# A change to a kernel

A Trainium2 kernel in Tile for eight cores. Each change is traced through the code before it is run; then its result is given, and at the end why.

## The inputs

From the reference program:

~~~python
kernel_name = 'mk_adj_resnorm_d4_adj_r2_62e921'
~~~

The reference program's inputs, by name, type and shape, before any split over the cores:

~~~text
x: bfloat16 [64, 128, 128]
adj: bfloat16 [64, 128, 128]
L0_gnn_Wq: bfloat16 [128, 128]
L0_gnn_Wk: bfloat16 [128, 128]
L0_gnn_Wv: bfloat16 [128, 128]
L1_gnn_W_l: bfloat16 [128, 128]
L1_gnn_W_r: bfloat16 [128, 128]
L1_gnn_w_attn: bfloat16 [16]
L2_gnn_W1: bfloat16 [256, 128]
L2_gnn_b1: bfloat16 [128]
L2_gnn_W2: bfloat16 [128, 128]
L2_gnn_b2: bfloat16 [128]
L2_gnn_gamma: bfloat16 [128]
L2_gnn_beta: bfloat16 [128]
L3_gnn_weight: bfloat16 [128, 128]
L3_gnn_bias: bfloat16 [128]
~~~

## The kernel

This version passes the check below.

~~~python
import numpy as np
import concourse.bass as bass
from concourse import mybir
from concourse.libnrt import PhysicalAddress, get_dma_mask_from_physical, logical_to_physical_core_id
FP32 = mybir.dt.float32
BF16 = mybir.dt.bfloat16
FP16 = mybir.dt.float16
AF = mybir.ActivationFunctionType
ALU = mybir.AluOpType
AX = mybir.AxisListType
G = 8
P = 128
NCH = 10
E = NCH * P
PIECES = [(0, 512), (512, 512), (1024, 256)]
BIG = -1.0e30
EPS = 1e-5
SLOPE = 0.2
def input_shard_spec():
    ax = ("core_a", "core_b", "hbm")
    return {"x": (ax, None, None), "adj": (ax, None, None)}
def kernel(tc, ins, outs):
    nc = tc.nc
    out = outs[0]
    nc.scalar.preload_act_table_set("natural_log_exp_and_others")
    with (
        tc.sbuf_pool(name="const", bufs=1) as cp,
        tc.sbuf_pool(name="keep", bufs=1) as kp,
        tc.psum_pool(name="pzx", bufs=2) as pzx,
        tc.psum_pool(name="pzy", bufs=1) as pzy,
        tc.psum_pool(name="pss", bufs=1) as pss,
        tc.psum_pool(name="pmy", bufs=2) as pmy,
    ):
      x4 = kp.tile([P, G, P], BF16, name="x4")
      with tc.sbuf_pool(name="work", bufs=2) as wp, tc.sbuf_pool(name="big", bufs=1) as bp, tc.sbuf_pool(name="w3", bufs=3) as w3, tc.sbuf_pool(name="w4", bufs=4) as w4:
        X = kp.tile([P, G, P], BF16, name="X")
        A = kp.tile([P, G, P], BF16, name="A")
        adj = ins["adj"].rearrange("g i j -> i g j")
        xin = ins["x"].rearrange("g n h -> n g h")
        def load(name, shape, src, eng):
            t = cp.tile(shape, BF16, name=name)
            eng.dma_start(out=t[:], in_=src)
            return t
        nc.sync.dma_start(out=A[:, 0:4, :], in_=adj[:, 0:4, :])
        nc.scalar.dma_start(out=X[:, 0:4, :], in_=xin[:, 0:4, :])
        Wq = load("Wq", [P, P], ins["L0_gnn_Wq"][:, :], nc.sync)
        Wk = load("Wk", [P, P], ins["L0_gnn_Wk"][:, :], nc.scalar)
        Wv = load("Wv", [P, P], ins["L0_gnn_Wv"][:, :], nc.sync)
        nc.sync.dma_start(out=A[:, 4:8, :], in_=adj[:, 4:8, :])
        nc.scalar.dma_start(out=X[:, 4:8, :], in_=xin[:, 4:8, :])
        Wl = load("Wl", [P, P], ins["L1_gnn_W_l"][:, :], nc.sync)
        Wr = load("Wr", [P, P], ins["L1_gnn_W_r"][:, :], nc.sync)
        rows = cp.tile([1, 6, P], BF16, name="rows")
        nc.sync.dma_start(out=rows[:, 5, 0:16], in_=ins["L1_gnn_w_attn"][:].unsqueeze(0))
        W1 = load("W1", [P, 2, P], ins["L2_gnn_W1"].rearrange("(a h) k -> h a k", a=2), nc.sync)
        W2 = load("W2", [P, P], ins["L2_gnn_W2"][:, :], nc.sync)
        for k, nm in enumerate(["L2_gnn_b1", "L2_gnn_b2", "L2_gnn_gamma", "L2_gnn_beta", "L3_gnn_bias"]):
            nc.sync.dma_start(out=rows[:, k, :], in_=ins[nm][:].unsqueeze(0))
        W3 = load("W3", [P, P], ins["L3_gnn_weight"][:, :], nc.sync)
        ones = cp.tile([P, P], BF16, name="ones")
        nc.vector.memset(ones[:], 1.0)
        ident = cp.tile([P, P], BF16, name="ident")
        nc.gpsimd.affine_select(out=ident[:], in_=ones[:], pattern=[[-1, P]], compare_op=ALU.is_equal, fill=0.0, base=0, channel_multiplier=1)
        U = cp.tile([P, P], BF16, name="U")
        nc.gpsimd.affine_select(out=U[:], in_=ones[:], pattern=[[1, P]], compare_op=ALU.is_gt, fill=0.0, base=0, channel_multiplier=-1)
        iota = cp.tile([P, E + 2], FP16, name="iota")
        nc.gpsimd.iota(iota[:], pattern=[[1, E + 2]], base=0, channel_multiplier=0, allow_small_or_imprecise_dtypes=True)
        icol = cp.tile([P, 1], BF16, name="icol")
        nc.gpsimd.iota(icol[:], pattern=[[1, 1]], base=1, channel_multiplier=1, allow_small_or_imprecise_dtypes=True)
        blk = cp.tile([P, 32], BF16, name="blk")
        nc.gpsimd.affine_select(out=blk[:], in_=ones[:, 0:32], pattern=[[-16, 32]], compare_op=ALU.is_ge, fill=0.0, base=0, channel_multiplier=1)
        nc.gpsimd.affine_select(out=blk[:], in_=blk[:], pattern=[[16, 32]], compare_op=ALU.is_ge, fill=0.0, base=15, channel_multiplier=-1)
        epsc = cp.tile([P, 1], FP32, name="epsc")
        nc.vector.memset(epsc[:], EPS)
        one_c = cp.tile([P, 1], FP32, name="one_c")
        nc.vector.memset(one_c[:], 1.0)
        ones16 = cp.tile([P, 1], BF16, name="ones16")
        nc.vector.memset(ones16[:], 1.0)
        C = cp.tile([P, P], BF16, name="C")
        nc.vector.tensor_scalar(out=C[:], in0=ident[:], scalar1=-1.0 / P, scalar2=None, op0=ALU.add)
        icolp = cp.tile([P, 32], BF16, name="icolp")
        icoln = cp.tile([P, 32], BF16, name="icoln")
        def mm(o, l, r, start=True, stop=True, **kw):
            nc.tensor.matmul(o, lhsT=l, rhs=r, start=start, stop=stop, **kw)
        Mqk = cp.tile([P, P], BF16, name="Mqk")
        WvTC = cp.tile([P, P], BF16, name="WvTC")
        WlrT = cp.tile([P, 2, P], BF16, name="WlrT")
        colsf = cp.tile([P, 8], FP32, name="colsf")
        W2c = cp.tile([P, P], BF16, name="W2c")
        W3c = cp.tile([P, P], BF16, name="W3c")
        gC = cp.tile([P, P], BF16, name="gC")
        b2c = cp.tile([P, 1], FP32, name="b2c")
        bg = cp.tile([P, 2], BF16, name="bg")
        rows2 = cp.tile([2, P], BF16, name="rows2")
        biasC = cp.tile([1, P], BF16, name="biasC")
        b1row = cp.tile([1, 2, P], BF16, name="b1row")
        wblk = cp.tile([P, 32], BF16, name="wblk")
        wblk8 = cp.tile([P, 32], BF16, name="wblk8")
        Wsl = cp.tile([P, 32], BF16, name="Wsl")
        def prep0():
            wps = pzy.tile([P, 512], FP32, name="zy")
            mm(wps[:, 0:128], Wq[:], Wk[:])
            nc.scalar.copy(out=Mqk[:], in_=wps[:, 0:128])
            mm(wps[:, 128:256], Wv[:], C[:])
            nc.scalar.copy(out=WvTC[:], in_=wps[:, 128:256])
        def prep1():
            wps = pzy.tile([P, 512], FP32, name="zy")
            mm(wps[:, 0:128], Wl[:], ident[:])
            mm(wps[:, 128:256], Wr[:], ident[:])
            nc.scalar.copy(out=WlrT[:].rearrange("p a b -> p (a b)"), in_=wps[:, 0:256])
            nc.gpsimd.tensor_copy(out=icolp[:], in_=icol[:].to_broadcast([P, 32]))
            nc.gpsimd.tensor_scalar(out=icoln[:], in0=icolp[:], scalar1=-1.0, scalar2=None, op0=ALU.mult)
            wex = cp.tile([1, 8, 16], BF16, name="wex")
            nc.gpsimd.tensor_copy(out=wex[:], in_=rows[:, 5, 0:16].unsqueeze(1).to_broadcast([1, 8, 16]))
            mm(wps[:, 256:257], wex[:].rearrange("o h f -> o (h f)"), ones[0:1, 0:1])
            nc.vector.tensor_copy(out=colsf[:, 5:6], in_=wps[:, 256:257])
            nc.vector.tensor_scalar(out=wblk[:], in0=blk[:], scalar1=colsf[:, 5:6], scalar2=None, op0=ALU.mult)
            nc.vector.tensor_scalar(out=wblk8[:], in0=wblk[:], scalar1=1.0 - SLOPE, scalar2=None, op0=ALU.mult)
            mm(wps[:, 288:320], Wl[:], wblk[:])
            nc.vector.tensor_scalar(out=Wsl[:], in0=wps[:, 288:320], scalar1=SLOPE, scalar2=None, op0=ALU.mult)
        def prep2():
            for src, dst in ((W2, W2c), (W3, W3c)):
                m = cp.tile([P, 1], FP32, name="wm")
                nc.vector.tensor_reduce(out=m[:], in_=src[:], axis=AX.X, op=ALU.add)
                nc.vector.tensor_scalar(out=m[:], in0=m[:], scalar1=1.0 / P, scalar2=None, op0=ALU.mult)
                nc.vector.tensor_scalar(out=dst[:], in0=src[:], scalar1=m[:], scalar2=None, op0=ALU.subtract)
            rps = pzy.tile([P, 512], FP32, name="zy")
            for k in (1, 2, 3):
                mm(rps[:, 300 + k : 301 + k], rows[:, k, :], ones[0:1, 0:1])
            nc.vector.tensor_copy(out=colsf[:, 1:4], in_=rps[:, 301:304])
            cb = cp.tile([P, 2], BF16, name="cb")
            nc.vector.tensor_copy(out=cb[:, 0:1], in_=rps[:, 301:302])
            mm(rps[:, 308:309], rows[:, 4, :], ones[0:1, 0:1])
            nc.vector.tensor_copy(out=cb[:, 1:2], in_=rps[:, 308:309])
            nc.vector.tensor_scalar(out=gC[:], in0=C[:], scalar1=colsf[:, 2:3], scalar2=None, op0=ALU.mult)
            mm(rps[:, 310:311], C[:], cb[:, 0:1])
            nc.vector.tensor_copy(out=b2c[:], in_=rps[:, 310:311])
            nc.vector.tensor_copy(out=bg[:, 0:1], in_=colsf[:, 3:4])
            nc.vector.tensor_tensor(out=bg[:, 1:2], in0=b2c[:], in1=colsf[:, 2:3], op=ALU.mult)
            mm(rps[0:2, 0:128], bg[:], C[:])
            nc.vector.tensor_copy(out=rows2[:], in_=rps[0:2, 0:128])
            mm(rps[0:1, 128:256], cb[:, 1:2], C[:])
            nc.vector.tensor_copy(out=biasC[:], in_=rps[0:1, 128:256])
            nc.vector.memset(b1row[:], 0.0)
            nc.vector.tensor_copy(out=b1row[:, 0, :], in_=rows[:, 0, :])
        deg = cp.tile([P, G], FP32, name="deg")
        degb = cp.tile([P, G], BF16, name="degb")
        lo = cp.tile([P, G], FP32, name="lo")
        hi = cp.tile([P, G], FP32, name="hi")
        him1 = cp.tile([P, G], FP32, name="him1")
        half = cp.tile([P, G], FP32, name="half")
        nmid = cp.tile([P, G], FP32, name="nmid")
        dn = cp.tile([P, G], FP32, name="dn")
        R = kp.tile([P, G, P], FP16, name="R")
        x1 = kp.tile([P, G, P], BF16, name="x1")
        x2 = kp.tile([P, G, P], BF16, name="x2")
        x3 = kp.tile([P, G, P], BF16, name="x3")
        AnT = kp.tile([P, G, P], BF16, name="AnT")
        SI, SJ, SIT = [None] * G, [None] * G, [None] * G
        scale = float(P) ** -0.5
        def zx(shape=(P, 4, P), dt=FP32):
            return pzx.tile(list(shape), dt, name="zx")
        def zy(shape=(P, 4, P), dt=FP32):
            return pzy.tile(list(shape), dt, name="zy")
        def sct(i, n):
            return pss.tile([P, n], FP32, name=f"sc{i}")
        def sm(shape, dt=FP32):
            return pmy.tile(list(shape), dt, name="my")
        def flat(ap):
            return ap.rearrange("p a b -> p (a b)")
        def evac(eng, o, i):
            if eng == "act":
                nc.scalar.copy(out=o, in_=i)
            else:
                nc.vector.tensor_copy(out=o, in_=i)
        def rsqrt_act(t, src, n, bias):
            nc.scalar.activation(out=t, in_=src, func=AF.Ln, bias=bias, scale=1.0 / n)
            nc.scalar.activation(out=t, in_=t, func=AF.Exp, scale=-0.5)
        def ln_graph(y, dst):
            sq = wp.tile([P, P], BF16, name="sq")
            ss = w4.tile([P, 1], FP32, name="ss")
            nc.scalar.activation(out=sq[:], in_=y, func=AF.Square, accum_out=ss[:])
            rsqrt_act(ss[:], ss[:], P, epsc[:])
            nc.vector.tensor_scalar(out=dst, in0=y, scalar1=ss[:], scalar2=None, op0=ALU.mult)
        def transpose4(src, name, m):
            ps = m([P, 4, P], BF16)
            for k in range(4):
                nc.tensor.transpose(ps[:, k, :], src[:, k, :], ident[:])
            t = wp.tile([P, 4, P], BF16, name=name)
            evac("act", t[:], ps[:])
            return t
        def degrees(q):
            s = slice(4 * q, 4 * q + 4)
            nc.vector.tensor_reduce(out=deg[:, s], in_=A[:, s, :], axis=AX.X, op=ALU.add)
            nc.vector.tensor_copy(out=degb[:, s], in_=deg[:, s])
            lops = zy([P, 4])
            mm(lops[:, 0:4], U[:], degb[:, s])
            nc.vector.tensor_copy(out=lo[:, s], in_=lops[:, 0:4])
            nc.vector.tensor_tensor(out=hi[:, s], in0=lo[:, s], in1=deg[:, s], op=ALU.add)
            nc.vector.tensor_scalar(out=him1[:, s], in0=hi[:, s], scalar1=-1.0, scalar2=None, op0=ALU.add)
            if True:
                nc.vector.tensor_scalar(out=half[:, s], in0=deg[:, s], scalar1=0.5, scalar2=None, op0=ALU.mult)
                nc.vector.scalar_tensor_tensor(out=nmid[:, s], in0=lo[:, s], scalar=-1.0, in1=half[:, s], op0=ALU.mult, op1=ALU.subtract)
                nc.vector.tensor_scalar(out=nmid[:, s], in0=nmid[:, s], scalar1=0.5, scalar2=None, op0=ALU.add)
            nc.scalar.activation(out=dn[:, s], in_=deg[:, s], func=AF.Ln, bias=one_c[:], scale=1.0)
            nc.scalar.activation(out=dn[:, s], in_=dn[:, s], func=AF.Exp, scale=-0.5)
        def structure(g, z):
            t = wp.tile([P, E], FP16, name="sit_t")
            si = kp.tile([P, E], BF16, name=f"SI{g}")
            nc.scalar.activation(out=t[:], in_=iota[:, 0:E], func=AF.Abs, bias=nmid[:, g : g + 1])
            nc.vector.tensor_scalar(out=si[:], in0=t[:], scalar1=half[:, g : g + 1], scalar2=None, op0=ALU.is_lt)
            cum = wp.tile([P, P], FP16, name="cum")
            nc.vector.tensor_tensor_scan(out=cum[:], data0=A[:, g, :], data1=A[:, g, :], initial=lo[:, g : g + 1], op0=ALU.add, op1=ALU.bypass)
            nc.vector.tensor_tensor(out=R[:, g, :], in0=cum[:], in1=A[:, g, :], op=ALU.mult)
            ie = pss.tile([P, NCH], FP32, name=f"sc{g % 3}") if g < 4 else sm([P, NCH])
            for c in range(NCH):
                mm(ie[:, c : c + 1], si[:, c * P : (c + 1) * P], icol[:])
            ies = kp.tile([P, NCH], FP32, name=f"ies{g}")
            nc.scalar.copy(out=ies[:], in_=ie[:, 0:NCH])
            sit = kp.tile([P, NCH, P], BF16, name=f"SIT{g}")
            for c in range(NCH):
                nc.gpsimd.tensor_scalar(out=sit[:, c, :], in0=iota[:, 1 : P + 1], scalar1=ies[:, c : c + 1], scalar2=None, op0=ALU.is_equal)
            yield
            sj = kp.tile([P, E], BF16, name=f"SJ{g}")
            for (o, w) in PIECES:
                ps = flat(z()[:])
                mm(ps[:, 0:w], R[:, g, :], si[:, o : o + w])
                nc.vector.tensor_tensor(out=sj[:, o : o + w], in0=ps[:, 0:w], in1=iota[:, o + 1 : o + w + 1], op=ALU.is_equal)
                yield
            SI[g], SJ[g], SIT[g] = si, sj, sit
        def layer0(q, z, m):
            g0 = 4 * q
            mbias = wp.tile([P, 4, P], BF16, name="mbias")
            nc.vector.tensor_scalar(out=mbias[:], in0=A[:, g0 : g0 + 4, :], scalar1=0.0, scalar2=BIG, op0=ALU.is_equal, op1=ALU.mult)
            xT = transpose4(X[:, g0 : g0 + 4, :], "xT", m)
            yield
            tps = z()
            mm(flat(tps[:]), Mqk[:], flat(xT[:]))
            TT = wp.tile([P, 4, P], BF16, name="TT")
            evac("act", TT[:], tps[:])
            yield
            lps = z()
            for k in range(4):
                mm(lps[:, k, :], TT[:, k, :], xT[:, k, :])
            em = wp.tile([P, 4, P], FP32, name="em")
            nc.vector.scalar_tensor_tensor(out=em[:], in0=lps[:], scalar=scale, in1=mbias[:], op0=ALU.mult, op1=ALU.add)
            mx = wp.tile([P, 4], FP32, name="mx")
            nc.vector.tensor_reduce(out=mx[:], in_=em[:], axis=AX.X, op=ALU.max, negate=True)
            yield
            pe = wp.tile([P, 4, P], BF16, name="pe")
            sm = wp.tile([P, 4], FP32, name="sm")
            for k in range(4):
                nc.scalar.activation(out=pe[:, k, :], in_=em[:, k, :], func=AF.Exp, bias=mx[:, k : k + 1], accum_out=sm[:, k : k + 1])
            nc.vector.reciprocal(out=sm[:], in_=sm[:])
            yield
            pr = wp.tile([P, 4, P], BF16, name="pr")
            for k in range(4):
                nc.vector.scalar_tensor_tensor(out=pr[:, k, :], in0=pe[:, k, :], scalar=sm[:, k : k + 1], in1=A[:, g0 + k, :], op0=ALU.mult, op1=ALU.add)
            yield
            pT = transpose4(pr, "pT", m)
            yield
            px = z()
            for k in range(4):
                mm(px[:, k, :], X[:, g0 + k, :], pT[:, k, :])
            pxT = wp.tile([P, 4, P], BF16, name="pxT")
            evac("act", pxT[:], px[:])
            yield
            y = z()
            for k in range(4):
                mm(y[:, k, :], pxT[:, k, :], WvTC[:], True, False)
                mm(y[:, k, :], xT[:, k, :], C[:], False, True)
            sq = wp.tile([P, P], BF16, name="sq")
            ss = wp.tile([P, 4], FP32, name="ss0")
            for k in range(4):
                nc.scalar.activation(out=sq[:], in_=y[:, k, :], func=AF.Square, accum_out=ss[:, k : k + 1])
            rsqrt_act(ss[:], ss[:], P, epsc[:])
            for k in range(4):
                nc.vector.tensor_scalar(out=x1[:, g0 + k, :], in0=y[:, k, :], scalar1=ss[:, k : k + 1], scalar2=None, op0=ALU.mult)
            yield
        GLR, PEXP = {}, {}
        def layer1_scores(q, z_, m):
            g0 = 4 * q
            xT = transpose4(x1[:, g0 : g0 + 4, :], "x1T", m)
            yield
            Glr = wp.tile([P, 4, 2, P], BF16, name="Glr")
            for k2 in range(2):
                ps = z_((P, 2, 2, P))
                for k in range(2):
                    mm(flat(ps[:, k]), xT[:, 2 * k2 + k, :], flat(WlrT[:]))
                evac("act", Glr[:, 2 * k2 : 2 * k2 + 2], ps[:])
                yield
            GLR[q] = Glr
            sl_ps = m([P, 4, 32])
            for k in range(4):
                mm(sl_ps[:, k, :], xT[:, k, :], Wsl[:])
            sl = wp.tile([P, 4, 32], BF16, name="sl")
            evac("act", sl[:], sl_ps[:])
            reset = bp.tile([P, E + 1], BF16, name="reset")
            nc.gpsimd.memset(reset[:, 0:1], 0.0)
            nc.gpsimd.memset(reset[:, E : E + 1], 0.0)
            scs = [sct(i, 512) for i in range(3)]
            for (o, w), ps in zip([(1, 512), (513, 512), (1025, 255)], scs):
                for k in range(4):
                    mm(ps[32 * k : 32 * k + 32, 0:w], icolp[:], SI[g0 + k][:, o : o + w], True, False, tile_position=(0, 32 * k))
                for k in range(4):
                    mm(ps[32 * k : 32 * k + 32, 0:w], icoln[:], SI[g0 + k][:, o - 1 : o + w - 1], False, True, tile_position=(0, 32 * k))
                nc.vector.tensor_scalar(out=reset[:, o : o + w], in0=ps[:, 0:w], scalar1=0.0, scalar2=BIG, op0=ALU.not_equal, op1=ALU.mult)
                yield
            mrun = bp.tile([P, E], FP32, name="mrun")
            def score(p, lz):
                (o, w), sc = PIECES[p], scs[p]
                for k in range(4):
                    mm(sc[32 * k : 32 * k + 32, 0:w], sl[:, k, :], SJ[g0 + k][:, o : o + w], True, False, tile_position=(0, 32 * k))
                for k in range(4):
                    mm(sc[32 * k : 32 * k + 32, 0:w], wblk8[:], lz[:, k, 0:w], False, True, tile_position=(0, 32 * k))
                init = -1.0e30 if o == 0 else mrun[:, o - 1 : o]
                nc.vector.tensor_tensor_scan(out=mrun[:, o : o + w], data0=reset[:, o : o + w], data1=sc[:, 0:w], initial=init, op0=ALU.add, op1=ALU.max)
            pend = None
            for p, (o, w) in enumerate(PIECES):
                lz = wp.tile([P, 4, 512], BF16, name="lz")
                for k in range(4):
                    g = g0 + k
                    z = flat(z_()[:])
                    mm(z[:, 0:w], Glr[:, k, 1, :], SI[g][:, o : o + w], True, False)
                    mm(z[:, 0:w], Glr[:, k, 0, :], SJ[g][:, o : o + w], False, True)
                    nc.scalar.activation(out=lz[:, k, 0:w], in_=z[:, 0:w], func=AF.Relu)
                    if k == 1 and pend:
                        score(*pend)
                    yield
                pend = (p, lz)
            score(*pend)
            yield
            nc.vector.tensor_tensor_scan(out=mrun[:, ::-1], data0=reset[:, E:0:-1], data1=mrun[:, ::-1], initial=-1.0e30, op0=ALU.add, op1=ALU.max)
            yield
            pexp = wp.tile([P, E], BF16, name="pexp")
            for (o, w), sc in zip(PIECES, scs):
                nc.vector.tensor_tensor(out=mrun[:, o : o + w], in0=sc[:, 0:w], in1=mrun[:, o : o + w], op=ALU.subtract)
                nc.scalar.activation(out=pexp[:, o : o + w], in_=mrun[:, o : o + w], func=AF.Exp)
            PEXP[q] = pexp
            yield
        def stream(q):
            g0 = 4 * q
            Glr, pexp = GLR[q], PEXP[q]
            V = bp.tile([P, 4, NCH, 136], BF16, name="V")
            for (c0, n) in [(0, 8), (8, 2)]:
                ps = zx((P, 8, P), BF16)
                for c in range(n):
                    nc.tensor.transpose(ps[:, c, :], pexp[:, (c0 + c) * P : (c0 + c + 1) * P], ident[:])
                nc.vector.tensor_copy(
                    out=V[:, :, c0 : c0 + n, 128:136],
                    in_=ps[:, 0:n, :].rearrange("p c (g h) -> p g c h", g=4)[:, :, :, 0:8],
                )
                yield
            hs, sqs, sitrs, ybs, Hijs = [None] * 4, [None] * 4, [None] * 4, [None] * 4, [None] * 4
            def values(k, p):
                c0, n = [(0, 4), (4, 4), (8, 2)][p]
                ps = zx()
                for c in range(n):
                    mm(ps[:, c, :], SJ[g0 + k][:, (c0 + c) * P : (c0 + c + 1) * P], Glr[:, k, 1, :])
                nc.vector.tensor_tensor(
                    out=V[:, k, c0 : c0 + n, 0:128].rearrange("p c (h f) -> p c h f", h=8),
                    in0=ps[:, 0:n, :].rearrange("p c (h f) -> p c h f", h=8),
                    in1=V[:, k, c0 : c0 + n, 128:136].unsqueeze(3).to_broadcast([P, n, 8, 16]),
                    op=ALU.mult,
                )
            def scatter(k):
                g = g0 + k
                u = sm([P, 136]) if q == 0 else zy([P, 136])
                for c in range(NCH):
                    mm(u[:], SIT[g][:, c, :], V[:, k, c, :], c == 0, c == NCH - 1)
                rd = wp.tile([P, 8], FP32, name="rd")
                nc.vector.reciprocal(out=rd[:], in_=u[:, 128:136])
                r = wp.tile([P, P], BF16, name="r")
                nc.vector.tensor_tensor(out=r[:].rearrange("p (h f) -> p h f", h=8), in0=u[:, 0:128].rearrange("p (h f) -> p h f", h=8), in1=rd[:].unsqueeze(2).to_broadcast([P, 8, 16]), op=ALU.mult)
                r2 = wp.tile([P, P], BF16, name="r2")
                nc.vector.scalar_tensor_tensor(out=r2[:], in0=r[:], scalar=SLOPE, in1=r[:], op0=ALU.mult, op1=ALU.max)
                y1 = wp.tile([P, P], FP32, name="y1")
                nm = wp.tile([P, 1], FP32, name="nm")
                nc.vector.scalar_tensor_tensor(out=y1[:], in0=r2[:], scalar=1.0, in1=x1[:, g, :], op0=ALU.mult, op1=ALU.add, accum_out=nm[:])
                nc.vector.tensor_scalar(out=nm[:], in0=nm[:], scalar1=-1.0 / P, scalar2=None, op0=ALU.mult)
                sq = wp.tile([P, P], BF16, name="sq")
                ss = w4.tile([P, 1], FP32, name="ss")
                nc.scalar.activation(out=sq[:], in_=y1[:], func=AF.Square, bias=nm[:], accum_out=ss[:])
                rsqrt_act(ss[:], ss[:], P, epsc[:])
                nc.vector.tensor_scalar(out=x2[:, g, :], in0=y1[:], scalar1=nm[:], scalar2=ss[:], op0=ALU.add, op1=ALU.mult)
            def hij(k):
                ps = sm([P, 2, P]) if q == 0 else zy([P, 2, P])
                mm(ps[:, 0, :], x2[:, g0 + k, :], ident[:])
                xT = wp.tile([P, P], BF16, name="x2T")
                evac("act", xT[:], ps[:, 0, :])
                mm(flat(ps[:]), xT[:], flat(W1[:]), True, False)
                mm(flat(ps[:]), ones[0:1, :], flat(b1row[:]), False, True)
                Hijs[k] = w3.tile([P, 2, P], BF16, name="Hij")
                evac("act", Hijs[k][:], ps[:])
            def za(k, p):
                g = g0 + k
                o, w = PIECES[p]
                if p == 0:
                    hs[k] = w3.tile([P, E], BF16, name="h")
                z = flat(zx()[:])
                mm(z[:, 0:w], Hijs[k][:, 0, :], SI[g][:, o : o + w], True, False)
                mm(z[:, 0:w], Hijs[k][:, 1, :], SJ[g][:, o : o + w], False, True)
                if q == 1 and p == 1:
                    nc.vector.tensor_scalar(out=hs[k][:, o : o + w], in0=z[:, 0:w], scalar1=0.0, scalar2=None, op0=ALU.max)
                else:
                    nc.scalar.activation(out=hs[k][:, o : o + w], in_=z[:, 0:w], func=AF.Relu)
            def yt(k, p):
                o, w = PIECES[p]
                if p == 0:
                    sqs[k] = w3.tile([P, E], BF16, name="sqT")
                yT = flat(zx()[:]) if q == 0 else sct(p % 2, 512)
                mm(yT[:, 0:w], W2c[:], hs[k][:, o : o + w])
                nc.scalar.activation(out=sqs[k][:, o : o + w], in_=yT[:, 0:w], func=AF.Square, bias=b2c[:])
            def rstd(k):
                var = sm([P, NCH])
                for c in range(NCH):
                    mm(var[:, c : c + 1], sqs[k][:, c * P : (c + 1) * P], ones16[:])
                re = wp.tile([P, NCH], FP32, name="re")
                rsqrt_act(re[:], var[:, 0:NCH], P, epsc[:])
                sitrs[k] = w3.tile([P, NCH, P], BF16, name="sitr")
                nc.gpsimd.tensor_tensor(out=sitrs[k][:], in0=SIT[g0 + k][:], in1=re[:].unsqueeze(2).to_broadcast([P, NCH, P]), op=ALU.mult)
            def yb(k, p):
                c0, n = [(0, 4), (4, 4), (8, 2)][p]
                if p == 0:
                    ybs[k] = w3.tile([P, NCH, P], BF16, name="yb")
                ps = zx() if q == 0 else pss.tile([P, 4, P], FP32, name="sc2")
                for c in range(n):
                    mm(ps[:, c, :], hs[k][:, (c0 + c) * P : (c0 + c + 1) * P], W2c[:])
                evac("act" if p == 1 and q == 0 else "dve", ybs[k][:, c0 : c0 + n, :], ps[:, 0:n, :])
            def agg(k):
                g = g0 + k
                ag = sm([P, P + 1])
                for c in range(NCH):
                    mm(ag[:, 0:P], ybs[k][:, c, :], sitrs[k][:, c, :], c == 0, c == NCH - 1)
                for c in range(NCH):
                    mm(ag[:, P : P + 1], sitrs[k][:, c, :], ones16[:], c == 0, c == NCH - 1)
                dr = wp.tile([P, 2], BF16, name="dr")
                nc.vector.tensor_copy(out=dr[:, 0:1], in_=deg[:, g : g + 1])
                nc.vector.tensor_copy(out=dr[:, 1:2], in_=ag[:, P : P + 1])
                aggT = wp.tile([P, P], BF16, name="aggT")
                evac("act", aggT[:], ag[:, 0:P])
                mm(ag[0:2, 0:P], dr[:], ident[:])
                drow = wp.tile([2, P], BF16, name="drow")
                nc.vector.tensor_copy(out=drow[:], in_=ag[0:2, 0:P])
                y = ag[:, 0:P]
                mm(y, ident[:], x2[:, g, :], True, False)
                mm(y, aggT[:], gC[:], False, False)
                mm(y, drow[:], rows2[:], False, True)
                ln_graph(y, x3[:, g, :])
            def layer3(k):
                g = g0 + k
                px = sm([P, P])[:]
                mm(px, x3[:, g, :], AnT[:, g, :])
                pxT = wp.tile([P, P], BF16, name="px3T")
                evac("act", pxT[:], px)
                y = px
                mm(y, ident[:], x3[:, g, :], True, False)
                mm(y, ones[0:1, :], biasC[:], False, False)
                mm(y, pxT[:], W3c[:], False, True)
                ln_graph(y, x4[:, g, :])
            for step in range(9):
                if 0 <= step - 1 < 4:
                    scatter(step - 1)
                    yield
                for p in range(3):
                    if step < 4:
                        values(step, p)
                    if 0 <= step - 1 < 4 and p == 2:
                        hij(step - 1)
                    if 0 <= step - 2 < 4:
                        za(step - 2, p)
                    if 0 <= step - 3 < 4:
                        yt(step - 3, p)
                        yb(step - 3, p)
                    yield
                if 0 <= step - 3 < 4:
                    rstd(step - 3)
                if 0 <= step - 4 < 4:
                    agg(step - 4)
                    yield
                if 0 <= step - 5 < 4:
                    layer3(step - 5)
                yield
        def norm_adj(q):
            g0 = 4 * q
            B = wp.tile([P, 4, P], BF16, name="Bn")
            nc.gpsimd.tensor_tensor(out=B[:], in0=A[:, g0 : g0 + 4, :], in1=ident[:].unsqueeze(1).to_broadcast([P, 4, P]), op=ALU.add)
            nc.gpsimd.tensor_tensor(out=B[:], in0=B[:], in1=dn[:, g0 : g0 + 4].unsqueeze(2).to_broadcast([P, 4, P]), op=ALU.mult)
            ps = sm([P, 4, P], BF16)
            for k in range(4):
                nc.tensor.transpose(ps[:, k, :], B[:, k, :], ident[:])
            nc.vector.tensor_tensor(out=AnT[:, g0 : g0 + 4, :], in0=ps[:], in1=dn[:, g0 : g0 + 4].unsqueeze(2).to_broadcast([P, 4, P]), op=ALU.mult)
            yield
        def chain(*gens):
            for gg in gens:
                yield from gg
        def call(f, *a):
            f(*a)
            yield
        def run(*pairs):
            live = [list(p) for p in pairs]
            while live:
                for p in list(live):
                    for _ in range(p[1]):
                        try:
                            next(p[0])
                        except StopIteration:
                            live.remove(p)
                            break
        bufs = [nc.dram_tensor(f"gather{q}", [8, 4, P, P], BF16) for q in range(2)]
        def send(cc, q):
            total = 0
            for lg in range(8):
                ps, pd = [logical_to_physical_core_id(c, 0, trn_type="TRN2") for c in (lg, 0)]
                total += bin(get_dma_mask_from_physical(ps, pd)).count("1")
            for arm in tc.SwitchCoreId([mybir.EngineType.Pool, mybir.EngineType.SP], n=256):
                r = arm.logical % 8
                dst = logical_to_physical_core_id(arm.logical - r, arm.node_id_4 & 1, trn_type="TRN2")
                pa = PhysicalAddress.from_phys(dst)
                cc.remote_dma(
                    bufs[q][r].rearrange("g n f -> n g f"),
                    x4[:, 4 * q : 4 * q + 4, :],
                    remote_sem=cc.sems[q],
                    pid=pa.pnc,
                    routing_id=pa.rid,
                    dma_engine_mask=get_dma_mask_from_physical(arm.pa.phys, dst),
                )
                if r == 0:
                    cc.wait_inc(cc.sems[q], total, acquire=[bufs[q][:]])
                    o = out.rearrange("(r q g) n f -> q r (g n f)", r=8, q=2)[q]
                    nc.sync.dma_start(out=o, in_=bufs[q].rearrange("r g n f -> r (g n f)"))
        degrees(0)
        prep0()
        run((layer0(0, zx, sm), 1), (chain(*[structure(g, zy) for g in range(4)], call(prep1)), 2))
        degrees(1)
        run((layer1_scores(0, zx, zx), 2), (chain(layer0(1, zy, sm), call(prep2), *[structure(g, zy) for g in range(4, 8)], norm_adj(0), norm_adj(1)), 2))
        with tc.collective(replica_groups=[list(range(8))], shared_outs=[b[:] for b in bufs], sems=2) as cc:
            run((stream(0), 1), (layer1_scores(1, zy, zy), 1))
            send(cc, 0)
            run((stream(1), 1))
            send(cc, 1)
~~~

## The check

Each version is built for the chip and then run in the instruction-level simulator with its race detector on. The run must end, and the outputs must be finite and agree with the reference within bounds. A version can fail by a data race, a semaphore race, a deadlock, NaN or inf, wrong values, a read of memory that it has not written, or a refusal by the build. The simulator fills memory that was never written with NaN and refuses most reads of bytes that still belong to an earlier tile. Tile gives a tile its slot at its first write; tiles of one tag take their slots in the order in which the code first writes them, while other ready work may be reordered; a deadlock over slots is found when the kernel is built.

## Change 1, to the kernel above

~~~diff
--- before.py
+++ after.py
@@ -26,10 +26,7 @@
     with (
         tc.sbuf_pool(name="const", bufs=1) as cp,
         tc.sbuf_pool(name="keep", bufs=1) as kp,
-        tc.psum_pool(name="pzx", bufs=2) as pzx,
-        tc.psum_pool(name="pzy", bufs=1) as pzy,
-        tc.psum_pool(name="pss", bufs=1) as pss,
-        tc.psum_pool(name="pmy", bufs=2) as pmy,
+        tc.psum_pool(name="psum", bufs=1) as psum,
     ):
       x4 = kp.tile([P, G, P], BF16, name="x4")
       with tc.sbuf_pool(name="work", bufs=2) as wp, tc.sbuf_pool(name="big", bufs=1) as bp, tc.sbuf_pool(name="w3", bufs=3) as w3, tc.sbuf_pool(name="w4", bufs=4) as w4:
@@ -98,13 +95,13 @@
         wblk8 = cp.tile([P, 32], BF16, name="wblk8")
         Wsl = cp.tile([P, 32], BF16, name="Wsl")
         def prep0():
-            wps = pzy.tile([P, 512], FP32, name="zy")
+            wps = sm([P, 512])
             mm(wps[:, 0:128], Wq[:], Wk[:])
             nc.scalar.copy(out=Mqk[:], in_=wps[:, 0:128])
             mm(wps[:, 128:256], Wv[:], C[:])
             nc.scalar.copy(out=WvTC[:], in_=wps[:, 128:256])
         def prep1():
-            wps = pzy.tile([P, 512], FP32, name="zy")
+            wps = sm([P, 512])
             mm(wps[:, 0:128], Wl[:], ident[:])
             mm(wps[:, 128:256], Wr[:], ident[:])
             nc.scalar.copy(out=WlrT[:].rearrange("p a b -> p (a b)"), in_=wps[:, 0:256])
@@ -124,7 +121,7 @@
                 nc.vector.tensor_reduce(out=m[:], in_=src[:], axis=AX.X, op=ALU.add)
                 nc.vector.tensor_scalar(out=m[:], in0=m[:], scalar1=1.0 / P, scalar2=None, op0=ALU.mult)
                 nc.vector.tensor_scalar(out=dst[:], in0=src[:], scalar1=m[:], scalar2=None, op0=ALU.subtract)
-            rps = pzy.tile([P, 512], FP32, name="zy")
+            rps = sm([P, 512])
             for k in (1, 2, 3):
                 mm(rps[:, 300 + k : 301 + k], rows[:, k, :], ones[0:1, 0:1])
             nc.vector.tensor_copy(out=colsf[:, 1:4], in_=rps[:, 301:304])
@@ -158,14 +155,15 @@
         AnT = kp.tile([P, G, P], BF16, name="AnT")
         SI, SJ, SIT = [None] * G, [None] * G, [None] * G
         scale = float(P) ** -0.5
-        def zx(shape=(P, 4, P), dt=FP32):
-            return pzx.tile(list(shape), dt, name="zx")
-        def zy(shape=(P, 4, P), dt=FP32):
-            return pzy.tile(list(shape), dt, name="zy")
-        def sct(i, n):
-            return pss.tile([P, n], FP32, name=f"sc{i}")
-        def sm(shape, dt=FP32):
-            return pmy.tile(list(shape), dt, name="my")
+        class Banks:
+            def __init__(self, *ids):
+                self.ids, self.k = ids, 0
+            def __call__(self, shape=(P, 4, P), dt=FP32):
+                i = self.ids[self.k % len(self.ids)]
+                self.k += 1
+                return psum.tile(list(shape), dt, name=f"bank{i}")
+        zx, zy, sm = Banks(0, 1), Banks(2), Banks(3, 4)
+        scb = Banks(5, 6, 7)
         def flat(ap):
             return ap.rearrange("p a b -> p (a b)")
         def evac(eng, o, i):
@@ -193,7 +191,7 @@
             s = slice(4 * q, 4 * q + 4)
             nc.vector.tensor_reduce(out=deg[:, s], in_=A[:, s, :], axis=AX.X, op=ALU.add)
             nc.vector.tensor_copy(out=degb[:, s], in_=deg[:, s])
-            lops = zy([P, 4])
+            lops = sm([P, 4])
             mm(lops[:, 0:4], U[:], degb[:, s])
             nc.vector.tensor_copy(out=lo[:, s], in_=lops[:, 0:4])
             nc.vector.tensor_tensor(out=hi[:, s], in0=lo[:, s], in1=deg[:, s], op=ALU.add)
@@ -212,7 +210,7 @@
             cum = wp.tile([P, P], FP16, name="cum")
             nc.vector.tensor_tensor_scan(out=cum[:], data0=A[:, g, :], data1=A[:, g, :], initial=lo[:, g : g + 1], op0=ALU.add, op1=ALU.bypass)
             nc.vector.tensor_tensor(out=R[:, g, :], in0=cum[:], in1=A[:, g, :], op=ALU.mult)
-            ie = pss.tile([P, NCH], FP32, name=f"sc{g % 3}") if g < 4 else sm([P, NCH])
+            ie = (scb if g < 4 else sm)([P, NCH])
             for c in range(NCH):
                 mm(ie[:, c : c + 1], si[:, c * P : (c + 1) * P], icol[:])
             ies = kp.tile([P, NCH], FP32, name=f"ies{g}")
@@ -296,9 +294,9 @@
             sl = wp.tile([P, 4, 32], BF16, name="sl")
             evac("act", sl[:], sl_ps[:])
             reset = bp.tile([P, E + 1], BF16, name="reset")
-            nc.gpsimd.memset(reset[:, 0:1], 0.0)
-            nc.gpsimd.memset(reset[:, E : E + 1], 0.0)
-            scs = [sct(i, 512) for i in range(3)]
+            nc.vector.memset(reset[:, 0:1], 0.0)
+            nc.vector.memset(reset[:, E : E + 1], 0.0)
+            scs = [scb([P, 512]) for i in range(3)]
             for (o, w), ps in zip([(1, 512), (513, 512), (1025, 255)], scs):
                 for k in range(4):
                     mm(ps[32 * k : 32 * k + 32, 0:w], icolp[:], SI[g0 + k][:, o : o + w], True, False, tile_position=(0, 32 * k))
@@ -338,12 +336,13 @@
                 nc.scalar.activation(out=pexp[:, o : o + w], in_=mrun[:, o : o + w], func=AF.Exp)
             PEXP[q] = pexp
             yield
-        def stream(q):
-            g0 = 4 * q
-            Glr, pexp = GLR[q], PEXP[q]
-            V = bp.tile([P, 4, NCH, 136], BF16, name="V")
+        bv, bu, bh, bz, by, bb, ba, bl = [Banks(i) for i in (2, 3, 4, 0, 1, 5, 6, 7)]
+        def probs(q):
+            pexp = PEXP[q]
+            V = wp.tile([P, 4, NCH, 136], BF16, name="V")
+            VS[q] = V
             for (c0, n) in [(0, 8), (8, 2)]:
-                ps = zx((P, 8, P), BF16)
+                ps = bv((P, 8, P), BF16)
                 for c in range(n):
                     nc.tensor.transpose(ps[:, c, :], pexp[:, (c0 + c) * P : (c0 + c + 1) * P], ident[:])
                 nc.vector.tensor_copy(
@@ -351,10 +350,14 @@
                     in_=ps[:, 0:n, :].rearrange("p c (g h) -> p g c h", g=4)[:, :, :, 0:8],
                 )
                 yield
+        VS = {}
+        def stream(q):
+            g0 = 4 * q
+            Glr, V = GLR[q], VS[q]
             hs, sqs, sitrs, ybs, Hijs = [None] * 4, [None] * 4, [None] * 4, [None] * 4, [None] * 4
             def values(k, p):
                 c0, n = [(0, 4), (4, 4), (8, 2)][p]
-                ps = zx()
+                ps = bv()
                 for c in range(n):
                     mm(ps[:, c, :], SJ[g0 + k][:, (c0 + c) * P : (c0 + c + 1) * P], Glr[:, k, 1, :])
                 nc.vector.tensor_tensor(
@@ -365,7 +368,7 @@
                 )
             def scatter(k):
                 g = g0 + k
-                u = sm([P, 136]) if q == 0 else zy([P, 136])
+                u = bu([P, 136])
                 for c in range(NCH):
                     mm(u[:], SIT[g][:, c, :], V[:, k, c, :], c == 0, c == NCH - 1)
                 rd = wp.tile([P, 8], FP32, name="rd")
@@ -384,7 +387,7 @@
                 rsqrt_act(ss[:], ss[:], P, epsc[:])
                 nc.vector.tensor_scalar(out=x2[:, g, :], in0=y1[:], scalar1=nm[:], scalar2=ss[:], op0=ALU.add, op1=ALU.mult)
             def hij(k):
-                ps = sm([P, 2, P]) if q == 0 else zy([P, 2, P])
+                ps = bh([P, 2, P])
                 mm(ps[:, 0, :], x2[:, g0 + k, :], ident[:])
                 xT = wp.tile([P, P], BF16, name="x2T")
                 evac("act", xT[:], ps[:, 0, :])
@@ -397,22 +400,20 @@
                 o, w = PIECES[p]
                 if p == 0:
                     hs[k] = w3.tile([P, E], BF16, name="h")
-                z = flat(zx()[:])
+                z = flat(bz()[:])
                 mm(z[:, 0:w], Hijs[k][:, 0, :], SI[g][:, o : o + w], True, False)
                 mm(z[:, 0:w], Hijs[k][:, 1, :], SJ[g][:, o : o + w], False, True)
-                if q == 1 and p == 1:
-                    nc.vector.tensor_scalar(out=hs[k][:, o : o + w], in0=z[:, 0:w], scalar1=0.0, scalar2=None, op0=ALU.max)
-                else:
+                if True:
                     nc.scalar.activation(out=hs[k][:, o : o + w], in_=z[:, 0:w], func=AF.Relu)
             def yt(k, p):
                 o, w = PIECES[p]
                 if p == 0:
                     sqs[k] = w3.tile([P, E], BF16, name="sqT")
-                yT = flat(zx()[:]) if q == 0 else sct(p % 2, 512)
+                yT = flat(by()[:])
                 mm(yT[:, 0:w], W2c[:], hs[k][:, o : o + w])
                 nc.scalar.activation(out=sqs[k][:, o : o + w], in_=yT[:, 0:w], func=AF.Square, bias=b2c[:])
             def rstd(k):
-                var = sm([P, NCH])
+                var = ba([P, NCH])
                 for c in range(NCH):
                     mm(var[:, c : c + 1], sqs[k][:, c * P : (c + 1) * P], ones16[:])
                 re = wp.tile([P, NCH], FP32, name="re")
@@ -423,13 +424,13 @@
                 c0, n = [(0, 4), (4, 4), (8, 2)][p]
                 if p == 0:
                     ybs[k] = w3.tile([P, NCH, P], BF16, name="yb")
-                ps = zx() if q == 0 else pss.tile([P, 4, P], FP32, name="sc2")
+                ps = bb()
                 for c in range(n):
                     mm(ps[:, c, :], hs[k][:, (c0 + c) * P : (c0 + c + 1) * P], W2c[:])
-                evac("act" if p == 1 and q == 0 else "dve", ybs[k][:, c0 : c0 + n, :], ps[:, 0:n, :])
+                evac("dve", ybs[k][:, c0 : c0 + n, :], ps[:, 0:n, :])
             def agg(k):
                 g = g0 + k
-                ag = sm([P, P + 1])
+                ag = ba([P, P + 1])
                 for c in range(NCH):
                     mm(ag[:, 0:P], ybs[k][:, c, :], sitrs[k][:, c, :], c == 0, c == NCH - 1)
                 for c in range(NCH):
@@ -442,45 +443,53 @@
                 mm(ag[0:2, 0:P], dr[:], ident[:])
                 drow = wp.tile([2, P], BF16, name="drow")
                 nc.vector.tensor_copy(out=drow[:], in_=ag[0:2, 0:P])
-                y = ag[:, 0:P]
+                y = bl([P, P])[:]
                 mm(y, ident[:], x2[:, g, :], True, False)
                 mm(y, aggT[:], gC[:], False, False)
                 mm(y, drow[:], rows2[:], False, True)
                 ln_graph(y, x3[:, g, :])
             def layer3(k):
                 g = g0 + k
-                px = sm([P, P])[:]
+                px = bl([P, P])[:]
                 mm(px, x3[:, g, :], AnT[:, g, :])
                 pxT = wp.tile([P, P], BF16, name="px3T")
                 evac("act", pxT[:], px)
-                y = px
+                y = bl([P, P])[:]
                 mm(y, ident[:], x3[:, g, :], True, False)
                 mm(y, ones[0:1, :], biasC[:], False, False)
                 mm(y, pxT[:], W3c[:], False, True)
                 ln_graph(y, x4[:, g, :])
-            for step in range(9):
-                if 0 <= step - 1 < 4:
-                    scatter(step - 1)
+            return values, scatter, hij, za, yt, rstd, yb, agg, layer3
+        def pipeline():
+            fs = [stream(0), None]
+            def f(i, g, *a):
+                fs[g // 4][i](g % 4, *a)
+            for step in range(13):
+                if step == 3:
+                    yield from probs(1)
+                    fs[1] = stream(1)
+                def on(lag):
+                    return 0 <= step - lag < 8
+                for p in range(3):
+                    if on(0):
+                        f(0, step, p)
+                    if on(2):
+                        f(3, step - 2, p)
+                    if on(3):
+                        f(4, step - 3, p)
+                        f(6, step - 3, p)
+                    if p == 0 and on(1):
+                        f(1, step - 1)
+                    if p == 1 and on(4):
+                        f(7, step - 4)
                     yield
-                for p in range(3):
-                    if step < 4:
-                        values(step, p)
-                    if 0 <= step - 1 < 4 and p == 2:
-                        hij(step - 1)
-                    if 0 <= step - 2 < 4:
-                        za(step - 2, p)
-                    if 0 <= step - 3 < 4:
-                        yt(step - 3, p)
-                        yb(step - 3, p)
-                    yield
-                if 0 <= step - 3 < 4:
-                    rstd(step - 3)
-                if 0 <= step - 4 < 4:
-                    agg(step - 4)
-                    yield
-                if 0 <= step - 5 < 4:
-                    layer3(step - 5)
-                yield
+                if on(1):
+                    f(2, step - 1)
+                if on(3):
+                    f(5, step - 3)
+                if on(5):
+                    f(8, step - 5)
+                yield step
         def norm_adj(q):
             g0 = 4 * q
             B = wp.tile([P, 4, P], BF16, name="Bn")
@@ -490,7 +499,6 @@
             for k in range(4):
                 nc.tensor.transpose(ps[:, k, :], B[:, k, :], ident[:])
             nc.vector.tensor_tensor(out=AnT[:, g0 : g0 + 4, :], in0=ps[:], in1=dn[:, g0 : g0 + 4].unsqueeze(2).to_broadcast([P, 4, P]), op=ALU.mult)
-            yield
         def chain(*gens):
             for gg in gens:
                 yield from gg
@@ -530,12 +538,12 @@
                     o = out.rearrange("(r q g) n f -> q r (g n f)", r=8, q=2)[q]
                     nc.sync.dma_start(out=o, in_=bufs[q].rearrange("r g n f -> r (g n f)"))
         degrees(0)
+        degrees(1)
         prep0()
-        run((layer0(0, zx, sm), 1), (chain(*[structure(g, zy) for g in range(4)], call(prep1)), 2))
-        degrees(1)
-        run((layer1_scores(0, zx, zx), 2), (chain(layer0(1, zy, sm), call(prep2), *[structure(g, zy) for g in range(4, 8)], norm_adj(0), norm_adj(1)), 2))
+        run((layer0(0, zx, sm), 1), (chain(*[structure(g, zy) for g in range(4)], call(prep1), call(norm_adj, 0)), 2))
+        run((layer1_scores(0, zx, zx), 1), (layer0(1, sm, sm), 1), (chain(*[structure(g, zy) for g in range(4, 8)], call(norm_adj, 1), call(prep2)), 1))
         with tc.collective(replica_groups=[list(range(8))], shared_outs=[b[:] for b in bufs], sems=2) as cc:
-            run((stream(0), 1), (layer1_scores(1, zy, zy), 1))
-            send(cc, 0)
-            run((stream(1), 1))
-            send(cc, 1)
+            run((probs(0), 1), (layer1_scores(1, zx, zx), 2))
+            for step in pipeline():
+                if step in (8, 12):
+                    send(cc, step // 12)
~~~

### Trace

1. The diff, hunk by hunk.
 - Four PSUM pools become one, `psum`, `bufs=1`.
 - `prep0`, `prep1`, `prep2` and `degrees` take PSUM from `sm`.
 - `class Banks` picks the tag `bank{i}`: zx=0,1; zy=2; sm=3,4; scb=5,6,7.
 - `ie` comes from `scb` or `sm`; `scs` comes from `scb`; two `reset` memsets move from gpsimd to vector.
 - `probs(q)` is split out of `stream`; `V` moves from `bp` (1 buffer) to `wp` (2).
 - The stream helpers get one bank each: bv=2, bu=3, bh=4, bz=0, by=1, bb=5, ba=6, bl=7. `agg` and `layer3` put `y` in a tile from `bl`.
 - `za` always uses ScalarE; `yb` always evacuates on VectorE.
 - `pipeline()` replaces two streams of nine steps with 13 steps over g=0..7.
 - `norm_adj` loses its `yield`; the driver is reordered, and `send` runs at steps 8 and 12.

2. PSUM space. There are eight tags with one buffer each. The largest tiles are `[P, 512]` FP32 at 2048 B, `(P, 2, 2, P)` FP32 at 2048 B, and `(P, 8, P)` BF16 at 2048 B. Each is one bank, and the Trainium skill gives 8 banks of 2 KiB per partition. It fits exactly.

3. SBUF space, since `V` grows by 4·10·136·2 = 10880 B.
 - kp: eight [P,G,P] tiles are 16384; SI, SJ and SIT are 3·8·2560 = 61440; `ies` about 512. Sum 78336.
 - wp: the old tags sum to about 25600 per buffer (lz 4096, sit_t and pexp 2560 each, em and Glr 2048 each, nine tags of 1024, the rest small), so 51200; V adds 21760. Sum 72960.
 - bp: reset and mrun, about 7712. w3: (4·2560+512)·3 = 32256. w4: about 128. cp: about 11456.
 - Total about 202848 B against about 208 KiB. The margin is about 10 KB, with small tiles rounded to 32 B per partition.

4. Names. `prep0` mentions `sm`, which is assigned later in `kernel`, but the first calls are `degrees(0)` and `prep0()` at the end, after `zx, zy, sm = ...`. In `layer0`, `sm = wp.tile(...)` makes a local name; that function takes PSUM only through `z` and `m`, so the shadow is harmless. `VS = {}` follows `probs` but precedes its call. No use of `sct`, `pzx`, `pzy`, `pss` or `pmy` is left.

5. Can a single-buffer bank deadlock? That needs a second tile of a tag to be written, in code order, before the last access of the first.
 - Run 1: `layer0(0, zx, sm)` evacuates `xT`, `tps`, `lps`, `px` and `y` before the next yield. `structure` reads `ie` with `nc.scalar.copy(out=ies[:]...)` before its yield and each `z()` tile with the `is_equal`. `prep1` holds `wps`, but has no yield and takes no other PSUM tile.
 - scb counts: g=0..3 take banks 5, 6, 7, 5. `scs` then takes counter values 4, 5, 6, hence 6, 7, 5, and holds them to the end of scoring.
 - During that hold, `structure(4..7)` takes `ie` from `sm`, `layer0(1, sm, sm)` stays on 3 and 4, and `norm_adj(1)` and `prep2` use `sm`. Nothing else asks for 5, 6 or 7.
 - `layer1_scores(1, zx, zx)` takes scb values 7, 8, 9: banks 6, 7, 5 again, after the first set's last read. `probs(0)` beside it uses bank 2 only.
 - The pipeline starts only after that `run` returns, so banks 5, 6 and 7 are free for bb, ba and bl.

6. Pipeline banks. In `layer3`, `px` in bank 7 is read by `evac("act", pxT[:], px)` before the next `bl` tile is written, and later matmuls use `pxT`. In `agg`, `ag` in bank 6 is last read by the `drow` copy; `y` sits in bank 7 and is finished by `ln_graph`. `values`, `scatter`, `hij`, `za`, `yt`, `rstd` and `yb` each consume their tile before returning. No lifetimes overlap within a tag.

7. Accumulation in the new `y` tiles: the first matmul in `y` has start True and no other group opens in bank 7 until `stop`. That first write clears the bank's bits as the Trainium skill requires, so no stale sum enters.

8. Is everything written before it is read in the pipeline? The tuple order is values 0, scatter 1, hij 2, za 3, yt 4, rstd 5, yb 6, agg 7, layer3 8, matching the indices in `f`.
 - Step 0: values(0). Step 1: scatter(0) reads V written at step 0, then hij(0) reads x2.
 - Step 2: za(0) reads Hijs[0]. Step 3: `probs(1)` sets VS[1], then `fs[1] = stream(1)`; yt(0) and yb(0) read h from step 2; rstd(0).
 - Step 4: values(4) is the first use of `fs[1]`; scatter(3) still reads V of q=0, which holds the other wp slot. agg(0) reads ybs and sitrs of step 3.
 - Step 5: layer3(0) reads x3 of step 4. Step 12: layer3(7), the last graph.

9. w3 slots, 3 each. At step 4, `yb` tile 1 is created at p=0 while tile 0 waits for agg at p=1: two live. `sitr` and `Hij` reach at most two. `h` reaches two, za(g+1) writing while yb(g) reads. No rotation stalls on itself. In wp, `Glr` and `pexp` hold q=0 and q=1, two slots; `lz` keeps the pending piece and the current one.

10. `send`. Step 8 completes layer3(3), so x4[:, 0:4] is written; 8 // 12 = 0. Step 12 completes layer3(7); 12 // 12 = 1. The bare `yield`s give None, which is not in `(8, 12)`. Does Pool on core 0, if held by `wait_inc`, block a peer? Every core's first `remote_dma` takes its data only from its own graphs 0..3, and no peer waits for what core 0 does after its `wait_inc`. The two sends use `cc.sems[0]` and `cc.sems[1]`, so their increments cannot mix.

11. Driver order. `degrees(1)` now precedes `norm_adj`, so `dn` is set for both halves. `prep1` ends in run 1, before `layer1_scores(0)` reads WlrT, Wsl, icolp and wblk8. `prep2` ends in run 2, before the pipeline reads W2c, gC and biasC. SI[4..7] are set by the end of run 2, before `layer1_scores(1)`. `call(norm_adj, 0)` fits a plain function, since `call` supplies the yield.

12. Operands. VectorE memset of `reset` writes BF16 in SBUF, where the narrow-write rule for PSUM does not apply. The Relu on ScalarE and the copy on VectorE read PSUM legally. No GpSimd instruction gains a PSUM operand.

13. Forecast. No fault was found. The riskiest new access is bank 7 or 6 being shared by `scs`, `ag` and `y`; it is closed by `run((probs(0), 1), (layer1_scores(1, zx, zx), 2))` finishing before `pipeline()` begins. The remaining doubt is the SBUF total, about 10 KB under the limit. The version should pass.

Verdict before the run: it passes the check (chance of passing: 88 in 100).

### Result

The version passed the check.

## Why change 1 passed

A near version read memory that it had not written, or went out of bounds:

~~~text
concourse.bass_interp.WorkerFailure: Worker process crashed during simulation: 8 (exit code 1)
Worker 8 raised RuntimeError: Attempt to read data for sbuf tensor x4_104 (id: 6) accessed memory that's partially uninitialized
~~~

From that version to this one:

~~~diff
--- before.py
+++ after.py
@@ -490,5 +490,5 @@
                 if on(5):
                     f(8, step - 5)
-                yield
+                yield step
         def norm_adj(q):
             g0 = 4 * q
@@ -545,9 +545,5 @@
         with tc.collective(replica_groups=[list(range(8))], shared_outs=[b[:] for b in bufs], sems=2) as cc:
             run((probs(0), 1), (layer1_scores(1, zx, zx), 2))
-            pl = pipeline()
-            for i in range(36):
-                next(pl)
-            send(cc, 0)
-            for _ in pl:
-                pass
-            send(cc, 1)
+            for step in pipeline():
+                if step in (8, 12):
+                    send(cc, step // 12)
~~~

The easiest place to break is the moment of `send(cc, 0)`, which reads `x4[:, 4 * q : 4 * q + 4, :]`, for q=0 graphs 0 to 3. Graph 3 is written only by `layer3(3)`. That runs as `f(8, step - 5)` at step 8, after the three yields of the `p` loop and just before the step's last yield. In the version here that last yield is `yield step`, and `if step in (8, 12)` sends only on it. The other yields give None, the two inside `probs(1)` included.

The near version counted instead: `range(36)`. Each step yields 3 + 1 = 4 times, and step 3 yields 2 more in `probs(1)`. Steps 0 to 7 therefore give 34, and the 36th `next` stops at step 8 after `p == 1`. `layer3(3)` comes just before yield 38. Graphs 0 to 2 were written at steps 5 to 7 and `x4[:, 3, :]` was not. This fits "partially uninitialized" on `x4_104`; the message names the tensor but not the reading line, and in the code `remote_dma` in `send` is the only reader of `x4`.

The rule comes from the code and the message: Tile orders a read after writes already traced, so a write that the code emits later cannot feed it.

The trace in hindsight. The forecast was right. Step 10 decided it: step 8 "completes layer3(3)" before the send, and bare yields cannot match `(8, 12)`. Step 8 gave the lag table behind that. The recount gives 202848 B of SBUF, about 10 KB under the limit of about 208 KiB, and scb banks 5, 6, 7, 5, then 6, 7, 5 twice. Step 13 named banks 6 and 7 as the riskiest access, while the near version broke at the send that step 10 had closed. Step 10's conditional about Pool being held by `wait_inc` does not arise, since that call holds no engine by default. The pass settles the doubt about SBUF space for this build. No run shows the chip: not run.

To carry over. When a send is interleaved with a generator that emits a pipeline, count every yield, those of `yield from` included, up to the call that writes the last slice sent. Tying the send to a value yielded after that call removes the count.
